# A change to a kernel

A Trainium2 kernel in raw Bass. Each change is traced through the code before it is run; then its result is given, and at the end why.

## The inputs

From the reference program:

~~~python
kernel_name = 'mk_seq_preln_d4_jaxref_r8_87b3b8'
~~~

The reference program's inputs, by name, type and shape:

~~~text
L0_attn_x: float32 [1, 2048, 128]
L0_attn_Wq: float32 [128, 128]
L0_attn_bq: float32 [128]
L0_attn_Wk: float32 [128, 128]
L0_attn_bk: float32 [128]
L0_attn_Wv: float32 [128, 128]
L0_attn_bv: float32 [128]
L0_attn_Wo: float32 [128, 128]
L0_attn_bo: float32 [128]
L0_ffn_W1: float32 [512, 128]
L0_ffn_W2: float32 [128, 512]
L0_ffn_ln_g: float32 [128]
L0_ffn_ln_b: float32 [128]
L0_ffn_router_W: float32 [64, 128]
L0_ffn_router_b: float32 [64]
L0_ffn_raw_U: float32 [64, 128]
L0_ffn_raw_V: float32 [64, 128]
L0_ffn_gamma: float32 [1, 1, 128]
L1_attn_Wq: float32 [128, 128]
L1_attn_bq: float32 [128]
L1_attn_Wk: float32 [128, 128]
L1_attn_bk: float32 [128]
L1_attn_Wv: float32 [128, 128]
L1_attn_bv: float32 [128]
L1_attn_Wo: float32 [128, 128]
L1_attn_bo: float32 [128]
L1_ffn_w1: float32 [128, 512]
L1_ffn_b1: float32 [512]
L1_ffn_w2: float32 [512, 128]
L1_ffn_b2: float32 [128]
L2_attn_Wq: float32 [128, 1024]
L2_attn_Wk: float32 [128, 256]
L2_attn_Wv: float32 [128, 256]
L2_attn_Wo: float32 [1024, 128]
L2_ffn_gate_w: float32 [128, 8]
L2_ffn_w1: float32 [8, 128, 512]
L2_ffn_b1: float32 [8, 512]
L2_ffn_w2: float32 [8, 512, 128]
L2_ffn_b2: float32 [8, 128]
L2_ffn_gamma: float32 [128]
L2_ffn_beta: float32 [128]
L3_attn_w_att_val: float32 [16, 8, 8]
L3_attn_wv_w: float32 [128, 128]
L3_attn_wv_b: float32 [128]
L3_attn_out_w: float32 [128, 128]
L3_attn_out_b: float32 [128]
L3_ffn_norm_scale: float32 [128]
L3_ffn_gate_w: float32 [128, 8]
L3_ffn_gate_b: float32 [8]
L3_ffn_mlp1_w: float32 [8, 128, 512]
L3_ffn_mlp1_b: float32 [8, 512]
L3_ffn_mlp2_w: float32 [8, 256, 128]
L3_ffn_mlp2_b: float32 [8, 128]
~~~

## The kernel

This version passes the check below. Parts that the changes do not touch are left out, as marked.

~~~python
from contextlib import ExitStack
import numpy as np
import concourse.bass as bass
from concourse import mybir
ALU = mybir.AluOpType
ACT = mybir.ActivationFunctionType
AX = mybir.AxisListType
F32 = mybir.dt.float32
BF16 = mybir.dt.bfloat16
F16 = mybir.dt.float16
P = 128
S = 2048
H = 16
CW = 512
CH = S // CW
# ... lines 16 to 22 left out
def stage_semaphores(nc, ctx, name):
# ... lines 24 to 27 left out
    def sem(n):
        taken.append(nc.alloc_semaphore(f"{name}_{n}"))
        return taken[-1]
    ctx.callback(clear)
    return sem
def after(eng, sem, value):
    if not (isinstance(value, int) and value <= 0):
        eng.wait_ge(sem, value)
class Shape:
    def __init__(self, wide, scale, ident, group, blocks, dtype, v_cols, v_dims, order, max_row0, max_scale,
                 max_banks, out_bank0, out_banks, o_rows, q_loads, k_loads):
        self.wide = wide
        self.scale = scale
# ... lines 41 to 56 left out
def attention_core(nc, psum, cfg, q_ring, k_res, xn, w_v, v_width, v_all, load_k, load_q, store_o, name):
    with ExitStack() as ctx:
        def sb(n, shape, dt):
            return ctx.enter_context(nc.sbuf_tensor(f"{name}_{n}", shape, dt))
        sem = stage_semaphores(nc, ctx, name)
# ... lines 62 to 115 left out
        def _(pe):
            def max_tile(hm, qt, c, early=False):
# ... lines 118 to 120 left out
                after(pe, max_taken, n - (CH if early else reuse(c)) + 1)
# ... lines 122 to 128 left out
            def turn_max(hm):
                pe.wait_ge(head_max, hm + 1)
                if cfg.wide:
                    after(pe, sum_copied, hm - 1)
                nc.tensor.transpose(psum[0:TT, TURN_BANK, 0:P], neg_max[:, :],
                                    cfg.ident[:, :]).then_inc(max_turned, 1)
            def score_tile(h, kt, c):
# ... lines 136 to 138 left out
                after(pe, exp_done, n - CH + 1)
# ... lines 140 to 146 left out
            def pv(h, kt, first):
                if kt == 0 and first == 0:
                    pe.wait_ge(v_head_ready, h + 1)
                    after(pe, out_copied, h)
# ... lines 151 to 191 left out
            for qt in range(TT):
                for c in range(CH):
                    max_tile(0, qt, c, early=True)
                after(pe, v_copied, qt - 1)
# ... lines 196 to 220 left out
        def _(act):
# ... lines 222 to 224 left out
            def head(h):
                for kt in range(TT):
                    for c in range(CH):
                        act.wait_ge(scores_ready, h * (TT * CH) + (CH * kt + c + 1))
                        if c == 0 and not (isinstance(h, int) and h == 0 and kt < 2):
# ... lines 230 to 234 left out
                        nc.scalar.activation(probs[:, CH * (kt % 2) + c, :], psum[:, c, :], ACT.Exp,
                                             scale=cfg.scale).then_inc(exp_done, 1)
# ... lines 237 to 239 left out
        def add_up(eng, engine, h, kt, c, added):
            if kt == 0:
                return
            if kt == 1 and c % 2 == 0:
                after(eng, sum_ready, h)
            eng.wait_ge(exp_done, h * (TT * CH) + (CH * kt + c + 1))
            after(eng, added, h * (2 * (TT - 1)) + 2 * (kt - 2) + c % 2 + 1)
            before = probs[:, c, :] if kt == 1 else sums[:, c, :]
            engine.tensor_tensor(sums[:, c, :], before, probs[:, CH * (kt % 2) + c, :], ALU.add).then_inc(added, 1)
        @block.vector
        def _(dve):
            def take_max(hm, qt, c, early=False):
                n = hm * (TT * CH) + (CH * qt + c)
                dve.wait_ge(max_ready, n + 1)
                if qt == 0 and c == 0:
                    after(dve, head_max, hm)
                nc.vector.reduce_max(tile_max[:, CH * qt + c:CH * qt + c + 1],
                                     psum[:, max_bank(c, early), :], AX.X).then_inc(max_taken, 1)
                if qt == TT - 1 and c == CH - 1:
                    dve.wait_ge(max_taken, n + 1)
                    after(dve, max_turned, hm)
# ... lines 261 to 263 left out
            def copy_row(hm):
                dve.wait_ge(max_turned, hm + 1)
                after(dve, split_step, hm * 5)
                nc.vector.tensor_copy(max_row[:, :], psum[0:TT, TURN_BANK, 0:P]).then_inc(max_copied, 1)
            def copy_out(h):
                dve.wait_ge(pv_done, (h + 1) * TT)
                after(dve, out_stored, h * (16 * CH))
                nc.vector.tensor_copy(out_sb[:, :, :], psum[:, cfg.out_bank0:cfg.out_bank0 + cfg.out_banks, :]
                                      ).then_inc(out_copied, 1)
            def copy_sum(h):
                dve.wait_ge(sum_ready, h + 1)
                after(dve, sum_stored, h * 16)
# ... lines 276 to 315 left out
        def _(pool):
# ... lines 317 to 324 left out
            def fill_v(h):
                after(pool, pv_done, h * TT)
# ... lines 327 to 329 left out
            def split_max(hm):
                k = hm * 5
                pool.wait_ge(max_copied, hm + 1)
                after(pool, max_rows_in, hm * 48)
                nc.gpsimd.tensor_tensor(max_parts[:, 0, :], max_row[:, :], scale_row[:, :],
                                        ALU.mult).then_inc(split_step, 1)
                nc.gpsimd.tensor_tensor(max_rest[:, :], max_row[:, :], scale_row[:, :],
                                        ALU.mult).then_inc(split_step, 1)
# ... lines 338 to 365 left out
        def _(sp):
            def put_max_rows(hm):
                sp.wait_ge(split_step, (hm + 1) * 5)
                for j in range(3):
                    dst = q_ring[cfg.max_row0 + j:cfg.max_row0 + j + 1,
                                 bass.ds((hm % 4) * (cfg.blocks * S) + (cfg.blocks - 1) * S, S)]
                    sp.dma_start(dst, max_parts[:, j, :]).then_inc(max_rows_in, 16)
            def q_in(h):
                after(sp, exp_done, (h - 3) * (TT * CH))
                after(sp, q_loaded, h * (16 * cfg.q_loads))
# ... lines 376 to 406 left out
def attend(nc, psum, ident, xn, w_v, v_width, v_all, q_ring, k_res, q_dram, k_dram, o_dram, wide, scale, name):
    if wide:
        order = [("max", 0), ("score", 0), ("score", 1), ("max", 1), ("score", 2), ("score", 3), ("max", 2),
                 ("pv", 0), ("max", 3), ("pv", 2)]
        cfg = Shape(wide=True, scale=scale, ident=ident, group=4, blocks=2, dtype=F16, v_cols=64, v_dims=64,
# ... lines 412 to 429 left out
    else:
        order = [("max", 0), ("score", 0), ("score", 1), ("max", 1), ("score", 2), ("score", 3), ("max", 2),
                 ("max", 3), ("pv", 0)]
        cfg = Shape(wide=False, scale=scale, ident=ident, group=1, blocks=1, dtype=BF16, v_cols=32, v_dims=8,
# ... lines 434 to 450 left out
def normalise(nc, psum, name, src, dst, mean_w, pick, eps, centre=True, gain=None, shift=None):
    with ExitStack() as ctx:
        def sb(n, shape, dt=F32):
            return ctx.enter_context(nc.sbuf_tensor(f"{name}_{n}", shape, dt))
        sem = stage_semaphores(nc, ctx, name)
# ... lines 456 to 458 left out
        scale = sb("scale", [P, CW])
# ... lines 460 to 482 left out
        def _(pe):
# ... lines 484 to 492 left out
            for c in range(CH):
                if centre:
                    pe.wait_ge(centred_ready, c + 1)
                nc.tensor.matmul(psum[:, c, :], pick[:, c * P:(c + 1) * P], scale[:, :], start=True,
                                 stop=True).then_inc(picked, 1)
        @block.scalar
        def _(act):
# ... lines 500 to 505 left out
            nc.scalar.activation(spread[:, :], psum[:, VAR_BANK, :], ACT.Sqrt,
                                 bias=eps_col[:, :]).then_inc(spread_ready, 1)
        @block.vector
        def _(dve):
# ... lines 510 to 516 left out
            nc.vector.reciprocal(scale[:, :], spread[:, :]).then_inc(scale_ready, 1)
# ... lines 518 to 521 left out
            for c in range(CH):
                dve.wait_ge(picked, c + 1)
                if gain is None:
                    nc.vector.tensor_tensor(part(dst, c), part(centred, c), psum[:, c, :],
                                            ALU.mult).then_inc(unit_ready, 1)
                else:
                    nc.vector.scalar_tensor_tensor(part(dst, c), part(centred, c), affine[:, 0:1], psum[:, c, :],
                                                   ALU.mult, ALU.mult).then_inc(unit_ready, 1)
            if shift is not None:
                for c in range(CH):
                    dve.wait_ge(unit_ready, c + 1)
                    nc.vector.tensor_scalar(part(dst, c), part(dst, c), affine[:, 1:2], None, ALU.add)
def preset(eng, engine, q_ring, k_res, wide, n, done):
    half = k_res.shape[1] // 2
    q_half = q_ring.shape[1] // 2
    engine.memset(q_ring[:, n * q_half:(n + 1) * q_half].bitcast(F32), 0.0).then_inc(done, 1)
    eng.wait_ge(done, 1)
    if wide:
        for i, at in enumerate(range(n * half + S, (n + 1) * half, 2 * S)):
            engine.memset(k_res[64:P, at:at + S], MAX_UNIT).then_inc(done, 1)
            eng.wait_ge(done, i + 2)
    else:
        engine.memset(k_res[:, n * half:(n + 1) * half].bitcast(F32), ONE_PAIR).then_inc(done, 1)
def project(nc, psum, name, xn, jobs, w_loads, rope, w_v, w_v_dram, rings=None, mean_w=None, exp_scale=None,
# ... lines 546 to 551 left out
    with ExitStack() as ctx:
        def sb(n, shape, dt=F32):
            return ctx.enter_context(nc.sbuf_tensor(f"{name}_{n}", shape, dt))
        sem = stage_semaphores(nc, ctx, name)
# ... lines 556 to 597 left out
        def slot(c, n):
            return (c * J + n) % R if isinstance(c, int) else n % R
        def turns(c, n):
            return (c * J + n) // R if isinstance(c, int) else c * (J // R) + n // R
        def over_values(eng, steps):
            def chunk(c):
                for n in range(J):
                    for do, lag in steps:
                        if not isinstance(c, int) or c * J + n >= lag:
# ... lines 607 to 626 left out
        def _(sp):
            for dst, src in loads:
                sp.dma_start(dst, src).then_inc(w_in, 16)
# ... lines 630 to 642 left out
        def _(pe):
# ... lines 644 to 652 left out
            def matmul(c, n):
                after(pe, turned_done if rope is not None else value_ready, count(c, n - 1))
                x_c = xn[:, bass.ds(c * CW, CW)]
                mm = nc.tensor.matmul(psum[:, n % 2, :], w[:, n, :], x_c, start=True, stop=True)
                if rope is not None:
                    mm = nc.tensor.matmul(psum[:, 2 + n % 2, :], w_turned[:, n, :], x_c, start=True, stop=True)
                mm.then_inc(proj_ready, 1)
            over_values(pe, [(matmul, 0)])
        @block.scalar
        def _(act):
            act.wait_ge(w_in, 16 * len(loads))
            if not narrow:
                nc.scalar.activation(squares[:, :, :], w[:, :, :], ACT.Square).then_inc(squares_ready, 1)
                act.wait_ge(step, 2)
                nc.scalar.activation(bound[:, :], bound[:, :], ACT.Sqrt, scale=2.0 * P * P).then_inc(root_ready, 1)
            def biased(c, n):
                act.wait_ge(proj_ready, count(c, n + 1))
                after(act, low_ready, count(c, n - R + 1))
                nc.scalar.activation(value[:, slot(c, n), :], psum[:, n % 2, :], ACT.Identity,
                                     bias=b[:, n:n + 1]).then_inc(value_ready, 1)
            def high(c, n):
                act.wait_ge(value_ready, count(c, n + 1))
                after(act, stored[slot(c, n)], turns(c, n) * 16)
# ... lines 676 to 681 left out
        def _(dve):
            if rings is not None:
                preset(dve, nc.vector, *rings, not narrow, 0, dve_set)
            if not narrow:
                done = [0]
                def link(ins):
                    done[0] += 1
                    ins.then_inc(step, 1)
                    dve.wait_ge(step, done[0])
# ... lines 691 to 693 left out
                done[0] = 2
# ... lines 695 to 699 left out
                link(nc.vector.tensor_scalar(factor[:, :], unit[:, :], QK_BOUND, None, ALU.mult))
                link(nc.vector.tensor_tensor(both[:, :], factor[:, 0:1], factor[:, 1:2], ALU.mult))
                link(nc.vector.reciprocal(exp_scale[:, :], both[:, :]))
                link(nc.vector.tensor_scalar(exp_scale[:, :], exp_scale[:, :], 0.125, None, ALU.mult))
                for t in (w, w_turned):
                    for k, at in ((0, slice(0, q_jobs)), (1, slice(q_jobs, J))):
                        nc.vector.tensor_scalar(t[:, at, :], t[:, at, :], factor[:, k:k + 1], None,
                                                ALU.mult).then_inc(weights_ready, 1)
# ... lines 708 to 710 left out
            def turn(c, n):
                dve.wait_ge(proj_ready, count(c, n + 1))
                after(dve, value_ready, count(c, n - R + 1))
                at = bass.ds(c * CW, CW)
                for dst, bank, bias, table in ((by_cos, n % 2, b, cos), (by_sin, 2 + n % 2, b_turned, sin)):
                    if narrow:
                        ins = nc.vector.scalar_tensor_tensor(dst[:, slot(c, n), :], psum[:, bank, :],
                                                             bias[:, n:n + 1], table[:, at], ALU.add, ALU.mult)
                    else:
                        ins = nc.vector.tensor_tensor(dst[:, slot(c, n), :], psum[:, bank, :], table[:, at], ALU.mult)
# ... lines 721 to 733 left out
        def _(pool):
            if rings is not None:
                preset(pool, nc.gpsimd, *rings, not narrow, 1, pool_set)
            def add(c, n):
                pool.wait_ge(turned_done, count(c, n + 1))
                after(pool, low_ready, count(c, n - R + 1))
                nc.gpsimd.tensor_tensor(value[:, slot(c, n), :], by_cos[:, slot(c, n), :], by_sin[:, slot(c, n), :],
                                        ALU.add).then_inc(value_ready, 1)
# ... lines 742 to 745 left out
            steps = [(add, 0)] if rope is not None else []
            if narrow:
                steps.append((subtract, 1))
            over_values(pool, steps)
def project_out(nc, psum, name, o_dram, d, w_dram, b_dram, b_v_dram, spread_dram, x):
# ... lines 751 to 753 left out
    with ExitStack() as ctx:
        def sb(n, shape, dt=F32):
            return ctx.enter_context(nc.sbuf_tensor(f"{name}_{n}", shape, dt))
        sem = stage_semaphores(nc, ctx, name)
# ... lines 758 to 776 left out
        y_part = sem("y_part")
# ... lines 778 to 802 left out
        def _(pe):
# ... lines 804 to 810 left out
            def spread_sums(n):
                c, g = units[n]
                after(pe, o_ready, n - 1)
                nc.tensor.matmul(psum[:, n % 2, :], spread[:, g * P:(g + 1) * P],
                                 inverse_row[:, c * CW:(c + 1) * CW], start=True, stop=True).then_inc(spread_ready, 1)
            def out(n):
                c, g = units[n]
                pe.wait_ge(o_ready, n + 1)
                nc.tensor.matmul(psum[:, CH + c, :], w[:, g, :], o_unit[:, n % 2, :],
                                 start=g == 0, stop=g == groups - 1).then_inc(y_part, 1)
# ... lines 821 to 826 left out
        def _(dve):
# ... lines 828 to 831 left out
            else:
                dve.wait_ge(bias_ready, 1)
                dve.wait_ge(consts_in, 16 * n_loads)
                nc.vector.tensor_tensor(b_all[:, :], psum[:, 3, 0:1], b[:, :], ALU.add).then_inc(b_ready, 1)
            n = 0
            for c in range(CH):
                for g in range(groups):
                    dve.wait_ge(o_in[g], 16)
                    dve.wait_ge(spread_ready, n + 1)
                    after(dve, y_part, n - 1)
                    nc.vector.tensor_tensor(o_unit[:, n % 2, :], o[:, g, c * CW:(c + 1) * CW], psum[:, n % 2, :],
                                            ALU.mult).then_inc(o_ready, 1)
                    n += 1
            dve.wait_ge(b_ready, 1)
            for c in range(CH):
                dve.wait_ge(y_part, groups * (c + 1))
                at = slice(c * CW, (c + 1) * CW)
                nc.vector.scalar_tensor_tensor(x[:, at], psum[:, CH + c, :], b_all[:, 0:1], x[:, at],
                                               ALU.add, ALU.add).then_inc(x_ready, 1)
def mlp(nc, psum, name, xn, w1_dram, b1_dram, w2_dram, b2_dram, x):
    HB = 4
    with ExitStack() as ctx:
        def sb(n, shape, dt=F32):
            return ctx.enter_context(nc.sbuf_tensor(f"{name}_{n}", shape, dt))
        sem = stage_semaphores(nc, ctx, name)
        w1 = sb("w1", [P, HB * P])
        w2 = sb("w2", [P, HB, P])
        b1 = sb("b1", [P, HB])
        b2 = sb("b2", [P, 1])
        hidden = sb("hidden", [P, HB, CW])
        w_in = sem("w_in")
        b_clear = sem("b_clear")
        h_ready = sem("h_ready")
        h_done = sem("h_done")
        y_ready = sem("y_ready")
        y_part = sem("y_part")
        x_ready = sem("x_ready")
        loads = [(w1[:, :], w1_dram), (w2[:, :, :], w2_dram)]
        if b1_dram is not None:
            loads += [(b1[:, :], b1_dram), (b2[:, :], b2_dram)]
        block = ctx.enter_context(nc.Block())
        @block.sync
        def _(sp):
            for dst, src in loads:
                sp.dma_start(dst, src).then_inc(w_in, 16)
        @block.tensor
        def _(pe):
            pe.wait_ge(w_in, 16 * len(loads))
            units = [(c, j) for c in range(CH) for j in range(HB)]
            def out(n):
                c, j = units[n]
                pe.wait_ge(h_done, n + 1)
                nc.tensor.matmul(psum[:, CH + c, :], w2[:, j, :], hidden[:, j, :], start=j == 0,
                                 stop=j == HB - 1).then_inc(y_part, 1)
            for n, (c, j) in enumerate(units):
                after(pe, h_done, n - 1)
                nc.tensor.matmul(psum[:, n % 2, :], w1[:, j * P:(j + 1) * P], xn[:, c * CW:(c + 1) * CW],
                                 start=True, stop=True).then_inc(h_ready, 1)
# ... lines 890 to 893 left out
        def _(act):
# ... lines 895 to 898 left out
            for c in range(CH):
                for j in range(HB):
                    act.wait_ge(h_ready, n + 1)
                    after(act, y_part, n - HB + 1)
                    nc.scalar.activation(hidden[:, j, :], psum[:, n % 2, :], ACT.Gelu,
                                         bias=b1[:, j:j + 1]).then_inc(h_done, 1)
                    n += 1
        @block.vector
        def _(dve):
            dve.wait_ge(w_in, 16 * len(loads))
            if b1_dram is None:
                nc.vector.memset(b2[:, :], 0.0).then_inc(y_ready, 1)
                nc.vector.memset(b1[:, :], 0.0).then_inc(b_clear, 1)
                dve.wait_ge(y_ready, 1)
            for c in range(CH):
                dve.wait_ge(y_part, HB * (c + 1))
                at = slice(c * CW, (c + 1) * CW)
                nc.vector.scalar_tensor_tensor(x[:, at], psum[:, CH + c, :], b2[:, 0:1], x[:, at],
                                               ALU.add, ALU.add).then_inc(x_ready, 1)
def route(nc, psum, name, t, w_dram, b_dram, E, gates_t, ident, kind):
    with ExitStack() as ctx:
        def sb(n, shape, dt=F32):
            return ctx.enter_context(nc.sbuf_tensor(f"{name}_{n}", shape, dt))
        sem = stage_semaphores(nc, ctx, name)
# ... lines 923 to 958 left out
        def _(pe):
            pe.wait_ge(w_in, 16 * n_loads)
            for i in range(TT):
                after(pe, logit_taken, i - 3)
# ... lines 963 to 969 left out
        def _(dve):
# ... lines 971 to 976 left out
            for i in range(TT):
# ... lines 978 to 980 left out
                else:
                    ins = nc.vector.tensor_tensor(logits[:, i, :], psum[:, i % 4, 0:E], b[:, :], ALU.add)
# ... lines 983 to 985 left out
            if kind == "latent":
                link(nc.vector.tensor_scalar(t1[:, :, :], logits[:, :, :], 10.0, -10.0, ALU.min, ALU.max))
                link(nc.vector.tensor_scalar(t2[:, :, :], t1[:, :, :], -1.0, None, ALU.mult))
                nc.vector.tensor_tensor(t3[:, :, :], t1[:, :, :], t2[:, :, :], ALU.min).then_inc(act_in, 1)
                dve.wait_ge(act_out, 1)
                link(nc.vector.tensor_scalar(t3[:, :, :], t2[:, :, :], 1.0, None, ALU.add))
                nc.vector.tensor_scalar(logits[:, :, :], t3[:, :, :], -1.0, None, ALU.add).then_inc(act_in, 1)
                dve.wait_ge(act_in, 2)
                link(nc.vector.reciprocal(gates[:, :, :], logits[:, :, :]))
                link(nc.vector.tensor_tensor(logits[:, :, :], t2[:, :, :], gates[:, :, :], ALU.mult))
                dve.wait_ge(act_out, 2)
                link(nc.vector.tensor_tensor(t2[:, :, :], logits[:, :, :], t3[:, :, :], ALU.mult))
                link(nc.vector.tensor_scalar(t3[:, :, :], t1[:, :, :], 0.0, None, ALU.max))
                link(nc.vector.tensor_tensor(t1[:, :, :], t3[:, :, :], t2[:, :, :], ALU.add))
# ... lines 1000 to 1006 left out
                link(nc.vector.tensor_tensor(t2[:, :, :], t1[:, :, :], t3[:, :, :], ALU.mult))
                nc.vector.tensor_reduce(col[:, :], top[:, :, :], AX.X, ALU.add).then_inc(act_in, 1)
                dve.wait_ge(act_in, 3)
                link(nc.vector.tensor_scalar(col2[:, :], col[:, :], 1e-6, None, ALU.add))
                link(nc.vector.reciprocal(col3[:, :], col2[:, :]))
                dve.wait_ge(act_out, 3)
                link(nc.vector.tensor_tensor(col2[:, :], col3[:, :], index_f[:, :, 0], ALU.mult))
                nc.vector.tensor_tensor(gates[:, :, :], t2[:, :, :],
                                        col2[:, :].unsqueeze(2).broadcast_to(full), ALU.mult).then_inc(gates_ready, 1)
            else:
# ... lines 1017 to 1021 left out
                if kind == "probs":
                    link(nc.vector.tensor_reduce(col2[:, :], t2[:, :, :], AX.X, ALU.add))
                    link(nc.vector.reciprocal(col3[:, :], col2[:, :]))
                    link(nc.vector.tensor_tensor(t3[:, :, :], t2[:, :, :],
                                                 col3[:, :].unsqueeze(2).broadcast_to(full), ALU.mult))
# ... lines 1027 to 1040 left out
                link(nc.vector.tensor_tensor(logits[:, :, :], t1[:, :, :], t3[:, :, :], ALU.add))
                link(nc.vector.tensor_tensor(t1[:, :, :], logits[:, :, :], t2[:, :, :], ALU.mult))
                link(nc.vector.tensor_reduce(col2[:, :], t1[:, :, :], AX.X, ALU.add))
                link(nc.vector.reciprocal(col3[:, :], col2[:, :]))
                nc.vector.tensor_tensor(gates[:, :, :], t1[:, :, :],
                                        col3[:, :].unsqueeze(2).broadcast_to(full), ALU.mult).then_inc(gates_ready, 1)
# ... lines 1047 to 1051 left out
        def _(act):
            act.wait_ge(act_in, 1)
            if kind == "latent":
# ... lines 1055 to 1057 left out
                act.wait_ge(act_in, 3)
                nc.scalar.activation(index_f[:, :, 0], col[:, :], ACT.Tanh).then_inc(act_out, 1)
            else:
                nc.scalar.activation(t2[:, :, :], t1[:, :, :], ACT.Exp).then_inc(act_out, 1)
def latent(nc, psum, name, xn, u_t_dram, u_dram, v_dram, gamma_dram, gates_t, x):
    E = 64
    with ExitStack() as ctx:
        def sb(n, shape, dt=F32):
            return ctx.enter_context(nc.sbuf_tensor(f"{name}_{n}", shape, dt))
        sem = stage_semaphores(nc, ctx, name)
        u_t = sb("u_t", [P, E])
        uv = sb("uv", [E, 2, P])
        squares = sb("squares", [E, 2, P])
        length = sb("length", [E, 2])
        root = sb("root", [E, 2])
        inverse = sb("inverse", [E, 2])
        both = sb("both", [E, 1])
        gamma = sb("gamma", [P, 1])
        mixed = sb("mixed", [E, CH, CW])
        w_in = sem("w_in")
        step = sem("step")
        length_ready = sem("length_ready")
        root_ready = sem("root_ready")
        h_ready = sem("h_ready")
        mixed_ready = sem("mixed_ready")
        y_ready = sem("y_ready")
        x_ready = sem("x_ready")
        block = ctx.enter_context(nc.Block())
        @block.sync
        def _(sp):
            for dst, src in ((u_t[:, :], u_t_dram), (uv[:, 0, :], u_dram), (uv[:, 1, :], v_dram),
                             (gamma[:, :], gamma_dram)):
                sp.dma_start(dst, src).then_inc(w_in, 16)
        @block.tensor
        def _(pe):
            pe.wait_ge(w_in, 64)
            for c in range(CH):
                nc.tensor.matmul(psum[0:E, c, :], u_t[:, :], xn[:, c * CW:(c + 1) * CW], start=True,
                                 stop=True).then_inc(h_ready, 1)
            for c in range(CH):
                pe.wait_ge(mixed_ready, c + 1)
                nc.tensor.matmul(psum[:, CH + c, :], uv[:, 1, :], mixed[:, c, :], start=True,
                                 stop=True).then_inc(y_ready, 1)
        @block.scalar
        def _(act):
            act.wait_ge(length_ready, 1)
            nc.scalar.activation(root[:, :], length[:, :], ACT.Sqrt).then_inc(root_ready, 1)
        @block.vector
        def _(dve):
            count = [0]
            def link(ins):
                count[0] += 1
                ins.then_inc(step, 1)
                dve.wait_ge(step, count[0])
            dve.wait_ge(w_in, 64)
            link(nc.vector.tensor_tensor(squares[:, :, :], uv[:, :, :], uv[:, :, :], ALU.mult))
            nc.vector.tensor_reduce(length[:, :], squares[:, :, :], AX.X, ALU.add).then_inc(length_ready, 1)
            dve.wait_ge(root_ready, 1)
            link(nc.vector.tensor_scalar(length[:, :], root[:, :], 1e-6, None, ALU.max))
            link(nc.vector.reciprocal(inverse[:, :], length[:, :]))
            link(nc.vector.tensor_tensor(both[:, :], inverse[:, 0:1], inverse[:, 1:2], ALU.mult))
            for c in range(CH):
                dve.wait_ge(h_ready, c + 1)
                nc.vector.scalar_tensor_tensor(mixed[:, c, :], psum[0:E, c, :], both[:, 0:1],
                                               gates_t[0:E, c * CW:(c + 1) * CW], ALU.mult,
                                               ALU.mult).then_inc(mixed_ready, 1)
            for c in range(CH):
                dve.wait_ge(y_ready, c + 1)
                at = slice(c * CW, (c + 1) * CW)
                nc.vector.scalar_tensor_tensor(x[:, at], psum[:, CH + c, :], gamma[:, 0:1], x[:, at],
                                               ALU.mult, ALU.add).then_inc(x_ready, 1)
def experts(nc, psum, name, t, residual, gates_t, gates_dram, w1_dram, b1_dram, w2_dram, b2_dram, x, kind):
    E, HB = 8, 4
    OB = 4 if kind == "gelu" else 2
    with ExitStack() as ctx:
        def sb(n, shape, dt=F32):
            return ctx.enter_context(nc.sbuf_tensor(f"{name}_{n}", shape, dt))
        sem = stage_semaphores(nc, ctx, name)
        w1 = sb("w1", [P, E, HB * P])
        w2 = sb("w2", [P, E, OB, P])
# ... lines 1138 to 1157 stand in the diff
        bias_ready = sem("bias_ready")
        total_step = sem("total_step")
        extra_ready = sem("extra_ready")
        x_ready = sem("x_ready")
        glu_ready = sem("glu_ready")
        sig_ready = sem("sig_ready")
        lin_ready = sem("lin_ready")
        prod_ready = sem("prod_ready")
        block = ctx.enter_context(nc.Block())
# ... lines 1167 to 1172 stand in the diff
                body(c)
        @block.sync
        def _(sp):
            sp.dma_start(gates_dram[:, :], gates_t[0:E, :]).then_inc(gates_out, 16)
            sp.dma_start(b1[:, :], b1_dram).then_inc(b_in, 16)
            sp.dma_start(b2[:, :], b2_dram).then_inc(b_in, 16)
            for e in range(E):
                sp.dma_start(w1[:, e, :], w1_dram[:, e, :]).then_inc(w_in[e], 16)
                sp.dma_start(w2[:, e, :, :], w2_dram[:, e, :, :]).then_inc(w_in[e], 16)
            sp.wait_ge(gates_out, 16)
            def chunk(c):
                after(sp, y_taken, c * E)
                sp.dma_start(gate[:, :, :], gates_dram[:, bass.ds(c * CW, CW)].partition_broadcast(P)
                             ).then_inc(gate_in, 16)
# ... lines 1187 to 1204 stand in the diff
                        k = e * HB + i
# ... lines 1206 to 1229 stand in the diff
                        for j in range(HB):
                            n = c * NH + (e * HB + j)
                            act.wait_ge(h_ready, n + 1)
                            after(act, y_part, n - HB + 1)
                            nc.scalar.activation(hidden[:, j, :], psum[:, j, :], ACT.Gelu,
# ... lines 1235 to 1245 stand in the diff
            dve.wait_ge(b_in, 32)
            def take(c, e):
                dve.wait_ge(y_part, c * NY + (e * OB + OB))
                after(dve, total_step, c * E + (e - 1))
                nc.vector.tensor_tensor(gated[:, e % 2, :], psum[:, 4 + e % 2, :], gate[:, e, :],
                                        ALU.mult).then_inc(y_taken, 1)
            def chunk(c):
                at = bass.ds(c * CW, CW)
                dve.wait_ge(bias_ready, c + 1)
                after(dve, total_step, c * E)
                nc.vector.tensor_tensor(extra[:, :], psum[:, 6, :], residual[:, at],
                                        ALU.add).then_inc(extra_ready, 1)
                dve.wait_ge(gate_in, (c + 1) * 16)
# ... lines 1259 to 1284 stand in the diff
            over_chunks(dve, chunk)
        @block.gpsimd
        def _(pool):
            def add_up(c, e):
                pool.wait_ge(y_taken, c * E + (e + 1))
                if e == 0:
                    pool.wait_ge(extra_ready, c + 1)
                    after(pool, x_ready, c)
                    nc.gpsimd.tensor_tensor(total[:, :], extra[:, :], gated[:, 0, :],
                                            ALU.add).then_inc(total_step, 1)
                else:
                    pool.wait_ge(total_step, c * E + e)
                    nc.gpsimd.tensor_tensor(total[:, :], total[:, :], gated[:, e % 2, :],
                                            ALU.add).then_inc(total_step, 1)
            def chunk(c):
# ... lines 1300 to 1310 stand in the diff
                add_up(c, E - 1)
                at = bass.ds(c * CW, CW)
                pool.wait_ge(total_step, (c + 1) * E)
                nc.gpsimd.tensor_tensor(x[:, at], x[:, at], total[:, :], ALU.add).then_inc(x_ready, 1)
            over_chunks(pool, chunk)
def block_stack(nc, a, out):
    with ExitStack() as ctx:
        psum = ctx.enter_context(nc.psum_tensor("psum", [P, 8, CW], F32))
        x = ctx.enter_context(nc.sbuf_tensor("x", [P, S], F32))
        xn = ctx.enter_context(nc.sbuf_tensor("xn", [P, S], F32))
        ident = ctx.enter_context(nc.sbuf_tensor("ident", [P, P], F32))
        mean_w = ctx.enter_context(nc.sbuf_tensor("mean_w", [P, P], F32))
        pick = ctx.enter_context(nc.sbuf_tensor("pick", [P, CH * P], F32))
        loaded = ctx.enter_context(nc.semaphore("loaded"))
        dve_set = ctx.enter_context(nc.semaphore("dve_set"))
        pool_set = ctx.enter_context(nc.semaphore("pool_set"))
        def dram(name, shape, dt=F32):
            return nc.dram_tensor(name, shape, dt).ap()
        def narrow_attention(n, jobs, w_loads, rope, q_ring, k_res, q_dram, k_dram, rings=None):
            o_dram = dram(f"o{n}", (H, 9, S))
            with nc.sbuf_tensor(f"v_all{n}", [P, TT, P], F32) as v_all, \
                    nc.sbuf_tensor(f"w_v{n}", [P, P], F32) as w_v:
                project(nc, psum, f"proj{n}", xn, jobs, w_loads, rope, w_v[:, :], a[f"l{n}_wv"], rings)
                attend(nc, psum, ident, xn, w_v, P, v_all, q_ring, k_res, q_dram, k_dram, o_dram, False,
                       8 ** -0.5, f"att{n}")
            project_out(nc, psum, f"out{n}", o_dram, 8, a[f"l{n}_wo"], a[f"l{n}_bo"], a[f"l{n}_bv"],
                        a["spread_narrow"], x)
        with nc.sbuf_tensor("q_ring", [P, 4 * S], BF16) as q_ring, nc.sbuf_tensor("k_res", [P, H * S], BF16) as k_res:
            with nc.Block() as block:
                @block.sync
                def _(sp):
                    for c in range(CH):
                        at = slice(c * CW, (c + 1) * CW)
                        sp.dma_start(x[:, at], a["x_t"][:, at]).then_inc(loaded, 16)
                    sp.dma_start(ident[:, :], a["identity"]).then_inc(loaded, 16)
                    sp.dma_start(pick[:, :], a["pick"]).then_inc(loaded, 16)
                    sp.wait_ge(loaded, 16 * (CH + 2))
                @block.vector
                def _(dve):
                    nc.vector.memset(mean_w[:, :], 1.0 / P)
                    preset(dve, nc.vector, q_ring, k_res, False, 0, dve_set)
                @block.gpsimd
                def _(pool):
                    preset(pool, nc.gpsimd, q_ring, k_res, False, 1, pool_set)
            normalise(nc, psum, "norm0a", x, xn, mean_w, pick, 1e-5)
            q, k = dram("q0", (3, P, S), BF16), dram("k0", (3, P, S), BF16)
            narrow_attention(0, [(a["l0_bq"], None, q), (a["l0_bk"], None, k)],
                             [(0, 1, a["l0_wq"], None), (1, 1, a["l0_wk"], None)], None, q_ring, k_res, q, k)
            normalise(nc, psum, "norm0f", x, xn, mean_w, pick, 1e-5)
            with nc.sbuf_tensor("gates0", [64, S], F32) as gates_t:
                with nc.sbuf_tensor("router_in0", [P, S], F32) as router_in:
                    normalise(nc, psum, "norm0r", xn, router_in, mean_w, pick, 1e-5, gain=a["l0_ln_g"],
                              shift=a["l0_ln_b"])
                    route(nc, psum, "route0", router_in, a["l0_router"], a["l0_router_b"], 64, gates_t, ident,
                          "latent")
                latent(nc, psum, "latent0", xn, a["l0_u_t"], a["l0_u"], a["l0_v"], a["l0_gamma"], gates_t, x)
            mlp(nc, psum, "mlp0", xn, a["l0_w1"], None, a["l0_w2"], None, x)
            normalise(nc, psum, "norm1a", x, xn, mean_w, pick, 1e-5)
            q, k = dram("q1", (3, P, S), BF16), dram("k1", (3, P, S), BF16)
            narrow_attention(1, [(a["l1_bq"], a["l1_bq_turned"], q), (a["l1_bk"], a["l1_bk_turned"], k)],
                             [(0, 1, a["l1_wq"], a["l1_wq_turned"]), (1, 1, a["l1_wk"], a["l1_wk_turned"])],
                             (a["l1_cos"], a["l1_sin"]), q_ring, k_res, q, k)
            normalise(nc, psum, "norm1f", x, xn, mean_w, pick, 1e-5)
            mlp(nc, psum, "mlp1", xn, a["l1_w1"], a["l1_b1"], a["l1_w2"], a["l1_b2"], x)
        normalise(nc, psum, "norm2a", x, xn, mean_w, pick, 1e-5)
        q, k, o = dram("q2", (2, 8 * P, S), F16), dram("k2", (2, 2 * P, S), F16), dram("o2", (H, 65, S))
        jobs = [(None, None, q[:, i * P:(i + 1) * P, :]) for i in range(8)]
        jobs += [(None, None, k[:, i * P:(i + 1) * P, :]) for i in range(2)]
        w_loads = [(0, 8, a["l2_wq"], a["l2_wq_turned"]), (8, 2, a["l2_wk"], a["l2_wk_turned"])]
        with nc.sbuf_tensor("v_all2", [P, TT, 2 * P], F32) as v_all, \
                nc.sbuf_tensor("w_v2", [P, 2 * P], F32) as w_v, nc.sbuf_tensor("exp_scale", [P, 1], F32) as exp_scale, \
                nc.sbuf_tensor("q_ring2", [P, 4 * 2 * S], F16) as q_ring, \
                nc.sbuf_tensor("k_res2", [P, 4 * 2 * S], F16) as k_res:
            project(nc, psum, "proj2", xn, jobs, w_loads, (a["l2_cos"], a["l2_sin"]), w_v[:, :], a["l2_wv"],
                    (q_ring, k_res), mean_w, exp_scale, 8)
            attend(nc, psum, ident, xn, w_v, 2 * P, v_all, q_ring, k_res, q, k, o, True, exp_scale[:, :], "att2")
        project_out(nc, psum, "out2", o, 64, a["l2_wo"], None, None, a["spread_wide"], x)
        normalise(nc, psum, "norm2f", x, xn, mean_w, pick, 1e-5)
        with nc.sbuf_tensor("gates2", [8, S], F32) as gates_t, nc.sbuf_tensor("expert_in2", [P, S], F32) as t:
            normalise(nc, psum, "norm2e", xn, t, mean_w, pick, 1e-5, gain=a["l2_gamma"], shift=a["l2_beta"])
            route(nc, psum, "route2", t, a["l2_gate"], None, 8, gates_t, ident, "probs")
            experts(nc, psum, "moe2", t, xn, gates_t, dram("gates2_dram", (8, S)), a["l2_w1"], a["l2_b1"], a["l2_w2"],
                    a["l2_b2"], x, "gelu")
        with nc.sbuf_tensor("q_ring3", [P, 4 * S], BF16) as q_ring, nc.sbuf_tensor("k_res3", [P, H * S], BF16) as k_res:
# ... lines 1395 to 1400 left out
        with nc.sbuf_tensor("gates3", [8, S], F32) as gates_t, nc.sbuf_tensor("expert_in3", [P, S], F32) as t:
            normalise(nc, psum, "norm3e", xn, t, mean_w, pick, 1e-5, centre=False, gain=a["l3_norm"])
            route(nc, psum, "route3", t, a["l3_gate"], a["l3_gate_b"], 8, gates_t, ident, "logits")
            experts(nc, psum, "moe3", t, xn, gates_t, dram("gates3_dram", (8, S)), a["l3_w1"], a["l3_b1"], a["l3_w2"],
                    a["l3_b2"], x, "swiglu")
# ... lines 1406 to 1472 left out
def kernel(**inputs):
# ... lines 1474 to 1477 left out
    for name, value in layout({k: np.asarray(v) for k, v in inputs.items()}).items():
        value = np.ascontiguousarray(value)
        arrays[f"in_{name}"] = value
        args[name] = nc.dram_tensor(f"in_{name}", value.shape, mybir.dt.from_np(value.dtype),
                                    kind="ExternalInput").ap()
    out = nc.dram_tensor("out_y_t", (P, S), F32, kind="ExternalOutput").ap()
# ... lines 1484 to 1486 left out
~~~

## The check

Each version is built for the chip and then run in the instruction-level simulator with its race detector on. The run must end, and the outputs must be finite and agree with the reference within bounds. A version can fail by a data race, a semaphore race, a deadlock, NaN or inf, wrong values, a read of memory that it has not written, or a refusal by the build. The simulator fills memory that was never written with NaN and refuses most reads of bytes that still belong to an earlier tile.

## Change 1, to the kernel above

~~~diff
--- before.py
+++ after.py
@@ -1138,20 +1138,20 @@
         b1 = sb("b1", [P, E * HB])
         b2 = sb("b2", [E, P])
         gate = sb("gate", [P, E, CW])
-        hidden = sb("hidden", [P, OB, CW])
+        hidden = sb("hidden", [P, 4, CW])
         gated = sb("gated", [P, 2, CW])
         total = sb("total", [P, CW])
         extra = sb("extra", [P, CW])
-        glu = sb("glu", [P, 2, CW])
-        sig = sb("sig", [P, 2, CW])
-        lin = sb("lin", [P, 2, CW])
-        prod = sb("prod", [P, 2, CW])
+        glu = sb("glu", [P, 4, CW])
+        sig = sb("sig", [P, 4, CW])
+        lin = sb("lin", [P, 4, CW])
+        prod = sb("prod", [P, 4, CW])
         w_in = [sem(f"w_in{e}") for e in range(E)]
         b_in = sem("b_in")
         gates_out = sem("gates_out")
         gate_in = sem("gate_in")
         h_ready = sem("h_ready")
-        h_taken = sem("h_taken")
+        raw_ready = sem("raw_ready")
         h_done = sem("h_done")
         y_part = sem("y_part")
         y_taken = sem("y_taken")
@@ -1167,6 +1167,7 @@
         order = [0, 1, 2, 3] if kind == "gelu" else [0, 2, 1, 3]
         NY = E * OB
         NH = E * HB
+        OUT_LAG = 2 if kind == "gelu" else 3
         def over_chunks(eng, body):
             body(0)
             with eng.Fori(1, CH) as c:
@@ -1187,18 +1188,18 @@
             over_chunks(sp, chunk)
         @block.tensor
         def _(pe):
-            def out(c, e, j):
-                pe.wait_ge(h_done, c * NY + (e * OB + j + 1))
+            def out(c, k):
+                e, j = k // OB, k % OB
+                pe.wait_ge(h_done, c * NY + (k + 1))
                 if j == 0:
                     after(pe, y_taken, c * E + (e - 1))
-                nc.tensor.matmul(psum[:, 4 + e % 2, :], w2[:, e, j, :], hidden[:, j, :], start=j == 0,
-                                 stop=j == OB - 1).then_inc(y_part, 1)
+                nc.tensor.matmul(psum[:, 4 + e % 2, :], w2[:, e % E, j, :], hidden[:, k % 4, :],
+                                 start=j == 0, stop=j == OB - 1).then_inc(y_part, 1)
             def chunk(c):
                 pe.wait_ge(b_in, 32)
                 after(pe, extra_ready, c)
                 nc.tensor.matmul(psum[:, 6, :], b2[:, :], gates_t[0:E, bass.ds(c * CW, CW)], start=True,
                                  stop=True).then_inc(bias_ready, 1)
-                waiting = []
                 for e in range(E):
                     pe.wait_ge(w_in[e], 32)
                     for i, j in enumerate(order):
@@ -1206,24 +1207,23 @@
                         if kind == "gelu":
                             after(pe, h_done, c * NH + (k - 3))
                         else:
-                            after(pe, h_taken, c * (NH // 2) + (k // 2 - 1))
+                            after(pe, raw_ready, c * NH + 2 * (k // 2 - 1))
                         nc.tensor.matmul(psum[:, k % 4, :], w1[:, e, j * P:(j + 1) * P],
                                          t[:, bass.ds(c * CW, CW)], start=True, stop=True).then_inc(h_ready, 1)
-                        if kind == "gelu":
-                            waiting.append((e, j))
-                            if len(waiting) > 2:
-                                out(c, *waiting.pop(0))
-                        else:
-                            if j >= 2:
-                                waiting.append((e, j - 2))
-                                if len(waiting) > 2:
-                                    out(c, *waiting.pop(0))
-                for e, j in waiting:
-                    out(c, e, j)
+                        done = k + 1 if kind == "gelu" else k // 2 + 1
+                        if (kind == "gelu" or j >= 2) and (not isinstance(c, int) or done > OUT_LAG):
+                            out(c, done - 1 - OUT_LAG)
             over_chunks(pe, chunk)
+            for k in range(-OUT_LAG, 0):
+                out(CH, k)
         @block.scalar
         def _(act):
             act.wait_ge(b_in, 32)
+            def gate_half(c, k):
+                act.wait_ge(glu_ready, c * NY + (k + 1))
+                after(act, h_done, c * NY + (k - 3))
+                nc.scalar.activation(sig[:, k % 4, :], glu[:, k % 4, :], ACT.Sigmoid,
+                                     scale=1.702).then_inc(sig_ready, 1)
             def chunk(c):
                 for e in range(E):
                     if kind == "gelu":
@@ -1235,11 +1235,18 @@
                                                  bias=b1[:, e * HB + j:e * HB + j + 1]).then_inc(h_done, 1)
                     else:
                         for j in range(2):
-                            n = c * NY + (e * 2 + j)
-                            act.wait_ge(glu_ready, n + 1)
-                            after(act, prod_ready, n - 1)
-                            nc.scalar.activation(sig[:, j, :], glu[:, j, :], ACT.Sigmoid,
-                                                 scale=1.702).then_inc(sig_ready, 1)
+                            k = e * 2 + j
+                            n = c * NY + k
+                            after(act, prod_ready, c * NY + (k - 3))
+                            for i, dst in ((0, glu), (1, lin)):
+                                b = e * HB + 2 * i + j
+                                act.wait_ge(h_ready, c * NH + (2 * k + i + 1))
+                                nc.scalar.activation(dst[:, k % 4, :], psum[:, (2 * k + i) % 4, :], ACT.Identity,
+                                                     bias=b1[:, b:b + 1]).then_inc(raw_ready, 1)
+                            if k:
+                                gate_half(c, k - 1)
+                if kind == "swiglu":
+                    gate_half(c, NY - 1)
             over_chunks(act, chunk)
         @block.vector
         def _(dve):
@@ -1259,26 +1266,19 @@
                 for e in range(E):
                     if kind == "swiglu":
                         for j in range(2):
-                            n = c * NY + (e * 2 + j)
-                            m = c * NH + (e * HB + 2 * j)
-                            bank = (e * HB + 2 * j) % 4
-                            dve.wait_ge(h_ready, m + 1)
-                            after(dve, prod_ready, n - 1)
-                            nc.vector.tensor_scalar(glu[:, j, :], psum[:, bank, :],
-                                                    b1[:, e * HB + j:e * HB + j + 1], 7.0, ALU.add,
+                            k = e * 2 + j
+                            dve.wait_ge(raw_ready, c * NH + (2 * k + 1))
+                            nc.vector.tensor_scalar(glu[:, k % 4, :], glu[:, k % 4, :], 7.0, None,
                                                     ALU.min).then_inc(glu_ready, 1)
-                            dve.wait_ge(h_ready, m + 2)
-                            dve.wait_ge(glu_ready, n + 1)
-                            after(dve, h_done, n - 1)
-                            nc.vector.tensor_scalar(lin[:, j, :], psum[:, bank + 1, :],
-                                                    b1[:, e * HB + 2 + j:e * HB + 3 + j], 7.0, ALU.add,
-                                                    ALU.min).then_inc(h_taken, 1)
-                            dve.wait_ge(h_taken, n + 1)
-                            nc.vector.tensor_scalar(lin[:, j, :], lin[:, j, :], -7.0, 1.0, ALU.max,
-                                                    ALU.add).then_inc(lin_ready, 1)
-                            dve.wait_ge(sig_ready, n + 1)
-                            nc.vector.tensor_tensor(prod[:, j, :], glu[:, j, :], sig[:, j, :],
-                                                    ALU.mult).then_inc(prod_ready, 1)
+                            dve.wait_ge(raw_ready, c * NH + (2 * k + 2))
+                            nc.vector.tensor_scalar(lin[:, k % 4, :], lin[:, k % 4, :], 7.0, -7.0, ALU.min,
+                                                    ALU.max).then_inc(lin_ready, 1)
+                            dve.wait_ge(glu_ready, c * NY + (k + 1))
+                            dve.wait_ge(lin_ready, c * NY + (k + 1))
+                            after(dve, h_done, c * NY + (k - 3))
+                            nc.vector.scalar_tensor_tensor(prod[:, k % 4, :], lin[:, k % 4, :], 1.0,
+                                                           glu[:, k % 4, :], ALU.add, ALU.mult
+                                                           ).then_inc(prod_ready, 1)
                     if e:
                         take(c, e - 1)
                 take(c, E - 1)
@@ -1300,11 +1300,11 @@
                 for e in range(E):
                     if kind == "swiglu":
                         for j in range(2):
-                            n = c * NY + (e * 2 + j)
-                            pool.wait_ge(prod_ready, n + 1)
-                            pool.wait_ge(lin_ready, n + 1)
-                            after(pool, y_part, n - 1)
-                            nc.gpsimd.tensor_tensor(hidden[:, j, :], prod[:, j, :], lin[:, j, :],
+                            k = e * 2 + j
+                            pool.wait_ge(prod_ready, c * NY + (k + 1))
+                            pool.wait_ge(sig_ready, c * NY + (k + 1))
+                            after(pool, y_part, c * NY + (k - 3))
+                            nc.gpsimd.tensor_tensor(hidden[:, k % 4, :], prod[:, k % 4, :], sig[:, k % 4, :],
                                                     ALU.mult).then_inc(h_done, 1)
                     if e:
                         add_up(c, e - 1)
~~~

### Trace

1. Hunks in order.
 - Buffers: `hidden`, `glu`, `sig`, `lin`, `prod` all become `[P, 4, CW]`; `h_taken` gives way to `raw_ready`.
 - `OUT_LAG` is 2 (gelu) or 3 (swiglu).
 - PE: `out(c, k)` takes a flat index, possibly negative; the `waiting` list goes; a tail loop runs `out(CH, k)`.
 - ACT: for swiglu it now evacuates banks 0–3 with `ACT.Identity` into `glu`/`lin`; `gate_half` does the sigmoid one piece later.
 - DVE: clips `glu` and `lin` in place, then forms `(lin + 1) * glu` in `prod`.
 - Pool: `hidden = prod * sig`, slot `k % 4`.

2. Space. In gelu: x and xn 16 KiB, constants 3, gates and `t` 16, `w1` 16, `w2` 16, `gate` 16, `hidden` 8, `gated`/`total`/`extra` 8, the four work buffers 32, biases under 1. That is about 132 KiB of roughly 208. Swiglu has a smaller `w2`. Room is ample.

3. Does the negative index pick the right weights and slot? Swiglu, k=-3: `k // 2` = -2, `k % 2` = 1; `w2[:, 6, 1]`, bank 4, slot `-3 % 4` = 1. The real piece is 13: expert 6, half 1, bank 4, slot 13 % 4 = 1. k=-2 gives expert 7, j=0, bank 5, slot 2, as piece 14. k=-1 gives expert 7, j=1, slot 3. Gelu, k=-2 gives expert 7, j=2, slot 2, as piece 30. NY is 16 or 32, both multiples of 4, so the ring continues across chunks. All match.

4. Is every piece issued exactly once? Swiglu chunk 0: `done > OUT_LAG` first holds at done=4 (k=7), giving `out(0, 0)`; the last is done=16, giving piece 12. Chunk 1, a loop register, runs -3 … 12; so do 2 and 3. The tail gives 13, 14, 15 of chunk 3. Counts: 13 + 16·3 + 3 = 64. Gelu: 30 + 32·3 + 2 = 128. Both equal CH·NY, so the `y_part` targets remain reachable.

5. PSUM banks 0–3 in swiglu. With p = k//2, PE waits `raw_ready` ≥ c·32 + 2(p−1). For p=2 that is 2: both banks of piece 0 have been read by ACT. For p=0 in chunk 1 it is 30: piece 14 is read, whose banks 0 and 1 are reused. ACT reads `(2k+i) % 4` after `h_ready` 2k+i+1. `order` [0,2,1,3] puts glu of half j at position 2j and lin at 2j+1, and the bias column `e*HB + 2*i + j` is j or 2+j: correct. No collision remains, since a bank's reader and next writer are ordered both ways.

6. Banks 4–6. `out` with j=0 waits `y_taken` ≥ c·8 + e−1, so the take of e−2 has finished reading that bank; for k=-2 in chunk 1 the target is 6, meaning experts 0–5 taken, and bank 5's last user was expert 5. The bias matmul of chunk c+1 now precedes the final three outs of chunk c. It uses bank 6 and waits `extra_ready` c+1 for that chunk, so the earlier read is over. The Trainium skill puts what `first_mm` clears at a single bank, so the open group in bank 5 is not disturbed.

7. `glu` and `lin` slots. ACT writes slot k%4 after `prod_ready` ≥ k−3, so DVE's in-place clips and product of piece k−4 are finished. But `gate_half(k-4)` also reads `glu`, and `prod` no longer depends on `sig`. Is that ACT read ordered with the ACT write? It was issued in iteration k−3. Piece k's `h_ready` comes from a matmul that waited for `raw_ready` 2(k−1), which covers the Identity ops of piece k−2, issued after that sigmoid on ACT. ACT is strict FIFO per the Trainium skill's PSUM page, so `act.wait_ge(h_ready, c * NH + (2 * k + i + 1))` closes it through PE.

8. Read-after-write on those slots. DVE's glu clip waits `raw_ready` 2k+1, lin clip 2k+2. The product waits its own `glu_ready` k+1 and `lin_ready` k+1, which the same-engine rule needs. The sigmoid waits `glu_ready` k+1. Removed waits: the old `sig_ready` wait moved to Pool; the old `h_done` wait guarding `lin` is unnecessary because Pool no longer reads it.

9. `sig`, `prod`, `hidden`. Writers of the first two wait `h_done` ≥ k−3, so Pool has consumed piece k−4. Pool waits `prod_ready` and `sig_ready` k+1, and `y_part` ≥ k−3 before overwriting `hidden`. At k=5: `h_done` 2 and `y_part` 2, covering piece 1 in slot 1. In gelu, ACT's `hidden[:, j, :]` equals slot `k % 4`, with the same `y_part` n−3.

10. Can the deeper pipeline deadlock in mid-chunk? DVE at expert e, after products 2e and 2e+1, takes e−1, needing `out(2e-1)`. PE issues that after the matmuls of piece 2e+2, which need raw piece 2e: already done. It also needs `h_done` 2e, hence sigmoid 2e−1, in ACT iteration 2e, waiting `glu_ready` 2e and `h_done` 2e−4, both earlier. Pool's hidden 2e+1 needs sigmoid 2e+1 in ACT iteration 2e+2, which needs PE's piece 2e+2, after `out(2e-2)` with `h_done` 2e−1: earlier too. No cycle.

11. And the chunk edge? `take(c, 7)` needs piece 15, issued in the next chunk after matmul piece 2. That waits raw piece 0, from ACT iteration 0, which needs `prod_ready` 16(c+1)−3, already reached, and calls no `gate_half`. Before it ACT ran `gate_half(15)`, needing `glu_ready` 16 and `h_done` 12 in that chunk. ACT iteration 1 then blocks on DVE's new `glu_ready`, but `out(-1)` does not need that. Piece 0's `out(-3)` needs hidden 13, piece 1's `out(-2)` hidden 14, and `out(-1)` hidden 15, which needs `y_part` 12: outs 0–11 were issued. After the last chunk the tail supplies the rest. Gelu similarly gets `out(-1)` at k=1, with ACT free to finish.

12. Legality and values. Identity reads PSUM and writes SBUF with a [P,1] bias, loaded before `act.wait_ge(b_in, 32)`. Pool touches only SBUF. `scalar_tensor_tensor` has both SBUF inputs at partition 0. min(lin+b, 7) then max −7, then (lin+1)·glu·sigmoid(1.702·glu) with clipped glu equals the old formula up to rounding.

13. Semaphores. Each of `raw_ready`, `glu_ready`, `lin_ready`, `sig_ready`, `prod_ready` has one incrementing engine; `h_done` has Pool in swiglu and ACT in gelu. All final counts are waited on.

14. Weighing: no fault found. The riskiest new access is ACT's overwrite of `glu[:, k % 4, :]` after its own sigmoid read; the `h_ready` wait with PE's `raw_ready` wait closes it. The forecast is a pass, with slight doubt over how the race detector treats that chain.

Verdict before the run: it passes the check (chance of passing: 88 in 100).

### Result

The version passed the check.

## Why change 1 passed

A near version deadlocked:

~~~text
DeadlockException: Deadlock detected!
simulate(): machine quiescent with 10 timeline(s) still parked — deadlock:
  Core 0: PE waits for PL, PL waits for ACT, ACT waits for PE.
  The program has branches, so an instruction said to be still to come may never run.
  Core 0: PE is stuck at I-20695 (Matmult, kernel.py:1194): moe3_h_done (Sem116) is 15 and must be >= 16. PL I-21798 (TensorTensor, kernel.py:1312) would add 1, but comes 1 instruction after I-21797, where PL is stuck; 16 more instructions would add to it.
[cut]
~~~

From that version to this one (the hunks that bear on the fault; 3 others are left out):

~~~diff
--- before.py
+++ after.py
@@ -1210,16 +1211,10 @@
                         nc.tensor.matmul(psum[:, k % 4, :], w1[:, e, j * P:(j + 1) * P],
                                          t[:, bass.ds(c * CW, CW)], start=True, stop=True).then_inc(h_ready, 1)
-                        if kind == "gelu":
-                            waiting.append((e, j))
-                            if len(waiting) > 2:
-                                out(c, *waiting.pop(0))
-                        else:
-                            if j >= 2:
-                                waiting.append((e, j - 2))
-                                if len(waiting) > 3:
-                                    out(c, *waiting.pop(0))
-                for e, j in waiting:
-                    out(c, e, j)
+                        done = k + 1 if kind == "gelu" else k // 2 + 1
+                        if (kind == "gelu" or j >= 2) and (not isinstance(c, int) or done > OUT_LAG):
+                            out(c, done - 1 - OUT_LAG)
             over_chunks(pe, chunk)
+            for k in range(-OUT_LAG, 0):
+                out(CH, k)
         @block.scalar
         def _(act):
@@ -1249,9 +1244,9 @@
                                 nc.scalar.activation(dst[:, k % 4, :], psum[:, (2 * k + i) % 4, :], ACT.Identity,
                                                      bias=b1[:, b:b + 1]).then_inc(raw_ready, 1)
-                            if k or not isinstance(c, int):
+                            if k:
                                 gate_half(c, k - 1)
+                if kind == "swiglu":
+                    gate_half(c, NY - 1)
             over_chunks(act, chunk)
-            if kind == "swiglu":
-                gate_half(CH, -1)
         @block.vector
         def _(dve):
~~~

The chunk edge could most easily break, because ACT runs each sigmoid one piece late. Pool's hidden for piece 15 waits `sig_ready` 16. Here `gate_half(c, NY - 1)` stands at the end of the same chunk, before ACT waits for any next-chunk `h_ready`, so that sigmoid needs no further matmul.

The near version ran it as `gate_half(c, k - 1)` at `k` = 0 of the next chunk, after Identity ops waiting on new `h_ready` counts. Its PE also flushed `for e, j in waiting: out(c, e, j)` before those matmuls. The message shows the ring: PE at I-20695 has `moe3_h_done` 15 and needs 16; PL I-21797 is the blocker, likely on `sig_ready`; ACT waits for PE.

The passing version breaks the ring twice: PE carries three outs into the next chunk through `out(c, done - 1 - OUT_LAG)`, and ACT no longer defers across the edge. By the printed waits either would suffice; each alone is not run. The deciding rule is from the code: an engine blocked in program order cannot reach the later instruction that would release it.

On a chip. No chip run of this version is shown, and a pass in the simulator leaves that open.

The trace in hindsight. The forecast was right. Step 11 decided it: "Before it ACT ran `gate_half(15)`" names the line missing in the near version, and its counts recompute (`h_done` 12, `y_part` 12, `out(-1)` after piece 2).

Step 6 is false in "the open group in bank 5": before the swiglu bias matmul PE has issued piece 12, expert 6, so the open group is in bank 4. Bank 5 holds for gelu, stopped at piece 29. Bank 6 is separate from both.

Step 14's doubt about the detector is settled. A fuller chain exists than step 7's: PE runs `out(k-4)`, waiting `h_done` k−3, before piece k's matmul, and Pool's hidden k−4 had waited for that sigmoid.

To carry over. When a loop defers one engine's work by an iteration, check at each chunk edge whether another engine waits for the deferred piece before issuing what the deferring engine waits on first.
